# A change to a kernel

A Trainium2 kernel in raw Bass. Each change is traced through the code before it is run; then its result is given, and at the end why.

## The inputs

From the reference program:

~~~python
kernel_name = 'mk_recurrent_d1_jaxref_r8_d7aa6b'
~~~

The reference program's inputs, by name, type and shape:

~~~text
L0_attn_x: float32 [16, 512, 128]
L0_attn_conv_w: float32 [128, 1, 4]
L0_attn_conv_b: float32 [128]
L0_attn_W_r: float32 [128, 128]
L0_attn_b_r: float32 [128]
L0_attn_W_i: float32 [128, 128]
L0_attn_b_i: float32 [128]
L0_attn_log_a: float32 [128]
L0_attn_W_out: float32 [128, 128]
L0_attn_gamma: float32 [128]
L0_ffn_wqkv: float32 [2, 128, 1536]
L0_ffn_q_scale: float32 [2, 64]
L0_ffn_k_scale: float32 [2, 64]
L0_ffn_wo: float32 [2, 512, 128]
L0_ffn_ln_g: float32 [2, 128]
L0_ffn_ln_b: float32 [2, 128]
L0_ffn_w1: float32 [2, 128, 682]
L0_ffn_b1: float32 [2, 682]
L0_ffn_w2: float32 [2, 341, 128]
L0_ffn_b2: float32 [2, 128]
~~~

## The kernel

This version passes the check below. Parts that the changes do not touch are left out, as marked.

~~~python
from contextlib import ExitStack
import numpy as np
import concourse.bass as bass
from concourse import mybir
F32 = mybir.dt.float32
BF16 = mybir.dt.bfloat16
F32R = mybir.dt.float32r
ALU = mybir.AluOpType
ACT = mybir.ActivationFunctionType
AX = mybir.AxisListType.X
NB, L, D = 16, 512, 128
TPB = L // 128
NT = NB * TPB
# ... lines 14 to 23 left out
def program(nc, d, out):
    ctx = ExitStack()
    with ctx:
        def sb(name, shape, dt=F32):
            return ctx.enter_context(nc.sbuf_tensor(name, shape, dt))
        def sem(name):
            return ctx.enter_context(nc.semaphore(name))
        X = sb("X", [128, NB * L])
        A = sb("A", [128, NB * L])
        B = sb("B", [128, NB * L])
# ... lines 34 to 47 left out
        mv = sb("mv", [128, TPB, 2])
        rst = sb("rst", [128, TPB])
# ... lines 50 to 61 left out
        hsh = sb("hsh", [128, 2, L])
        side = sb("side", [128, 3, L])
        hT = sb("hT", [128, 2, 2, L], F32R)
        ps = ctx.enter_context(nc.psum_tensor("ps", [128, 8, 512], F32))
# ... lines 66 to 73 left out
        with ExitStack() as phase:
# ... lines 75 to 78 left out
            hxr = sp_("hxr", [128, 2, 2, 3, L], F32R)
# ... lines 80 to 86 left out
        xr = [side[:, 0, :], side[:, 1, :]]
        xnb = side[:, 2, :]
        wk = [side[:, 0, :], side[:, 1, :]]
        wraw = B[:, 0:3 * INNER]
        qs0, qs1 = B[:, 2048:2304], oT[:, 2, 0:256]
# ... lines 92 to 94 left out
        w1 = norm[:, L:L + 2 * HID]
        w2 = norm[:, 128:L].rearrange("p (j d) -> p j d", j=3)
        xe = [oT[:, 0, :], oT[:, 1, :]]
        ge = [oT[:, 2, :], oT[:, 3, :]]
# ... lines 99 to 102 left out
        def seq(buf, b):
            return buf[:, b * L:(b + 1) * L]
        def tiles(buf):
            return buf.rearrange("p (t d) -> p t d", t=TPB)
        def heads(buf):
            return buf.rearrange("p (h e) -> p h e", e=DH)
# ... lines 109 to 117 stand in the diff
            sem(n_) for n_ in ("s_idf", "s_tab", "s_qks", "s_mask", "s_wts", "s_w1", "s_w2", "s_gam", "s_wq1", "s_hsh", "s_h2", "s_xa"))
        s_wq0 = [sem(f"s_wq0{c}") for c in range(3)]
        s_vlo = [sem(f"s_vlo{t}") for t in range(TPB)]
        s_vhi = [sem(f"s_vhi{t}") for t in range(TPB)]
        s_out = [sem("s_out0"), sem("s_out1")]
        s_qkv, s_vm, s_sim, s_tpq, s_tpk, s_tpp, s_av = (
            sem(n_) for n_ in ("s_qkv", "s_vm", "s_sim", "s_tpq", "s_tpk", "s_tpp", "s_av"))
        s_wo, s_mu, s_va, s_tx, s_mmo, s_ug, s_ua, s_y, s_gr, s_gi, s_te, s_b1 = (
# ... lines 126 to 138 stand in the diff
            sem(n_) for n_ in ("s_hxf", "s_xf", "s_cv", "s_xi", "s_a2n", "s_hs", "s_osum", "s_eg", "s_em", "s_eo"))
        s_zero, s_nmr, s_nrm, s_add, s_tn, s_pn, s_hi, s_h, s_hnlo, s_a2, s_in, s_hxlo = (
            sem(n_) for n_ in ("s_zero", "s_nmr", "s_nrm", "s_add", "s_tn", "s_pn", "s_hi", "s_h", "s_hnlo", "s_a2", "s_in", "s_hxlo"))
        def tensor(e):
            def mm(o, lhsT, rhs, start=True, stop=True):
                return e.matmul(o, lhsT, rhs, start=start, stop=stop, skip_group_check=True)
            def ln_turn(b, bank):
                e.wait_ge(s_nrm, b + 1)
                for t in range(TPB):
                    k = e.transpose(ps[:, bank, t * 128:(t + 1) * 128], xnb[:, t * 128:(t + 1) * 128], idf[:])
                k.then_inc(s_tx, 1)
            def product(o, b, t, n):
                for j, (p, q) in enumerate(THREE):
                    k = mm(o, hT[:, b % 2, p, t * 128:(t + 1) * 128], wqkv[:, q, n * 512:(n + 1) * 512], j == 0, j == 2)
                return k
            def qk_proj(l, i):
                b, t = divmod(i, TPB)
# ... lines 156 to 163 stand in the diff
                product(ps[:, 1, :], b, t, 1).then_inc(s_qkv, 1)
            def v_proj(l, i):
                n = l * NT + i
                b, t = divmod(i, TPB)
                if i == 0:
                    e.wait_ge(s_wlo, 4 * l + 3)
                if i >= 4:
                    e.wait_ge(s_o, n - 3)
                elif i:
                    e.wait_ge(s_v, n)
                product(ps[:, 7, :], b, t, 2).then_inc(s_vm, 1)
            def side_free(l, i):
                if i in (3, 4):
                    e.wait_ge(s_b1g, l + 1)
                if (b := hit(i, 5)) is not None:
                    e.wait_ge(s_xadd, 2 * (l * NB + b) + 1)
                elif (b := hit(i, 7)) is not None:
                    e.wait_ge(s_xadd, 2 * (l * NB + b) + 2)
                elif (b := hit(i, 8)) is not None:
                    e.wait_ge(s_hc, l * NB + b + 1)
                elif (b := hit(i, 10)) is not None:
                    e.wait_ge(s_rv, l * NB + b + 1)
                elif l and (b := hit(i, 6)) is not None:
                    e.wait_ge(s_osq, b + 1)
            def turn_p(l, i):
                n = l * NT + i
                e.wait_ge(s_qk, min(n + 2, l * NT + NT))
                e.wait_ge(s_kt, min(n + 2, l * NT + NT))
# ... lines 192 to 208 left out
            def sims(l, i):
                n, t = l * NT + i, i % TPB
                e.wait_ge(s_qk, n + 1)
                e.wait_ge(s_kt, n + 1)
# ... lines 213 to 280 left out
            def up_gate(l, b, j):
                m, (o, n) = l * NB + b, CH[j]
                if b:
                    e.wait_ge(s_gl, 3 * (m - 1) + j + 1)
                elif j < 2:
                    e.wait_ge(s_e, 2 * (l + 1) * NT - 1 + j)
                else:
                    e.wait_ge(s_PT, (l + 1) * NT)
                three(l, b, 3 + j, HID + o, n).then_inc(s_ug, 1)
            def up_in(l, b, j):
# ... lines 291 to 293 left out
                elif j == 0:
                    e.wait_ge(s_wlo, 4 * (l + 1))
                    e.wait_ge(s_hnlo, m + 1)
                    e.wait_ge(s_t2, (l + 1) * NT)
# ... lines 298 to 305 left out
            def down(l, b):
                m = l * NB + b
                if b == 0:
                    e.wait_ge(s_w2lo, l + 1)
                if b:
                    e.wait_ge(s_xf, m)
                for j, (o, n) in enumerate(CH):
                    e.wait_ge(s_hxhi, 3 * m + j + 1)
# ... lines 314 to 319 left out
            def gates(b):
# ... lines 321 to 323 left out
                elif b == 2:
                    e.wait_ge(s_hc, NB)
                elif b == 3:
                    e.wait_ge(s_rv, NB)
                else:
                    e.wait_ge(s_ti, b)
                mm(ps[:, 7, :], wr[:, 0, :], cv[b % 2]).then_inc(s_gr, 1)
            def gates2(b):
                e.wait_ge(s_r, b + 1)
                mm(ps[:, 7, :], wr[:, 1, :], cv[b % 2]).then_inc(s_gi, 1)
            def end_turn(b):
                e.wait_ge(s_xf, NB + b + 1)
# ... lines 336 to 342 stand in the diff
                k.then_inc(s_te, 1)
            e.wait_ge(s_idf, 16)
            ln_turn(0, 2)
            qk_proj(0, 0)
            for l in range(DEPTH):
# ... lines 348 to 354 stand in the diff
                        side_free(l, i - 1)
                        rec_out(b, 2)
# ... lines 357 to 363 stand in the diff
                        extra = True
                    if 0 <= i - 4 < NT:
# ... lines 366 to 368 left out
                    if i == NT + 2:
                        up_in(l, 0, 0)
# ... lines 371 to 388 stand in the diff
                        e.wait_ge(s_o, l * NT + 4 * b + 2)
                        if l == 0 and b == 0:
                            e.wait_ge(s_wts, 32)
                            e.wait_ge(s_x, 3)
                        proj(l, b, 0, 2)
                    if (b := hit(i, 7)) is not None:
                        e.wait_ge(s_o, l * NT + 4 * b + 4)
                        proj(l, b, 1, 2)
                    if (b := hit(i, 8)) is not None:
# ... lines 398 to 404 stand in the diff
                            e.wait_ge(s_xf, NB)
# ... lines 406 to 411 stand in the diff
                        up(l, b)
                    if l == 0 and b < NB:
                        gates(b)
                    if b == 0:
                        up_in(l, 0, 2)
# ... lines 417 to 422 stand in the diff
                        gates2(b)
                    if b == 1:
                        if l == 0:
                            e.wait_ge(s_ti, 2)
                        mean(l, NB - 1, 7)
                    if b == 2:
                        if l == 0:
                            e.wait_ge(s_ti, 3)
# ... lines 431 to 433 left out
        def scalar(e):
            act = e.activation
            def ln_root(b):
                e.wait_ge(s_st, b + 1)
                act(rst[:], mv[:, :, 1], ACT.Ln, bias=eps_ln).then_inc(s_ln0, 1)
                e.wait_ge(s_ln0, b + 1)
# ... lines 440 to 445 stand in the diff
            def rec_root2(b):
                w = wk[b % 2]
# ... lines 448 to 451 left out
            def rec_square(b, bank):
# ... lines 453 to 455 left out
                act(xnb, ps[:, bank, :], ACT.Square).then_inc(s_osq, 1)
# ... lines 457 to 461 left out
            def rec_scale(b):
                e.wait_ge(s_rms, 1)
                e.wait_ge(s_oa, b + 1)
                for t in range(TPB):
                    a = A[:, b * L + t * 128:b * L + (t + 1) * 128]
                    k = act(a, a, ACT.Copy, scale=ro[:, b, t:t + 1])
                k.then_inc(s_s, 1)
            def log_var(l, b, bank):
                m = l * NB + b
                e.wait_ge(s_va, m + 1)
                act(rsd[:], ps[:, bank, :], ACT.Ln, bias=eps_ln).then_inc(s_rv, 1)
            def root_var(l, b):
                m = l * NB + b
                e.wait_ge(s_rv, m + 1)
                act(rsd[:], rsd[:], ACT.Exp, scale=-0.5).then_inc(s_rs, 1)
            def square_hc(l, b):
# ... lines 478 to 481 left out
                act(rsd[:], sq[:], ACT.Square).then_inc(s_sqh, 1)
            def square(l, i):
                n = l * NT + i
                e.wait_ge(s_qkv, n + 1)
                if n:
                    e.wait_ge(s_ss, n)
                act(heads(sqk[:]), ps[:, 0:2, :].rearrange("p i (h e) -> p (i h) e", e=DH), ACT.Square).then_inc(s_sq, 1)
            def norm_rt(l, i):
                n = l * NT + i
                e.wait_ge(s_ss, n + 1)
# ... lines 492 to 524 left out
            def keep_q(l, i):
# ... lines 526 to 529 left out
                act(qT[:], ps[:, 5, :].rearrange("p (c q) -> p c q", c=4), ACT.Copy).then_inc(s_qk, 1)
            def keep_o(l, i):
# ... lines 532 to 537 left out
                act(oT[:, :, t * 128:(t + 1) * 128], ps[:, 7, :].rearrange("p (c q) -> p c q", c=4),
                    ACT.Copy).then_inc(s_o, 1)
            def split_hn(l, b):
# ... lines 541 to 544 left out
                act(hnr[:, b % 2, 0, :], seq(B, b), ACT.Copy).then_inc(s_hnhi, 1)
            def gelu(l, b, j):
# ... lines 547 to 552 left out
                act(gl[j][0:n, :], ps[0:n, 3 + j, :], ACT.Gelu, bias=b1g[0:n, 1, j:j + 1]).then_inc(s_gl, 1)
            def split_hx(l, b, j):
# ... lines 555 to 558 left out
                elif b > 1:
                    e.wait_ge(s_y, m - 1)
                act(hxr[0:n, b % 2, 0, j, :], hxf[0:n, j, :], ACT.Copy).then_inc(s_hxhi, 1)
            def conv(b):
                if b == 1:
                    e.wait_ge(s_wo, 2 * NB)
                elif b:
                    e.wait_ge(s_xi, b - 1)
                act(cv[b % 2], seq(A, b), ACT.Identity, scale=cw[3], bias=CB).then_inc(s_cv0, 1)
            def gates(b):
                e.wait_ge(s_gr, b + 1)
                e.wait_ge(s_hnlo, b + 1)
                act(seq(B, b), ps[:, 7, :], ACT.Tanh, scale=0.5, bias=hbr).then_inc(s_r, 1)
            def gates2(b):
# ... lines 573 to 575 left out
                act(ti[b % 2], ps[:, 7, :], ACT.Tanh, scale=0.5, bias=hbi).then_inc(s_ti, 1)
            def end_turn(b):
                e.wait_ge(s_te, b + 1)
# ... lines 579 to 593 stand in the diff
                    e.preload_act_table_set(ATTN)
                for i in range(NT + 4):
                    if 0 <= i - 1 < NT:
                        keep_v(l, i - 1)
                    if 0 <= i - 3 < NT:
# ... lines 599 to 605 stand in the diff
                    if 0 <= i - 4 < NT:
                        keep_o(l, i - 4)
                    if 0 < i - 1 < NT:
# ... lines 609 to 629 stand in the diff
                        if (b := hit(i, 6)) is not None:
# ... lines 631 to 642 stand in the diff
                        act(w2r[:, 0, :, :], w2, ACT.Copy).then_inc(s_w2hi, 1)
                    if i == NT + 1:
# ... lines 645 to 650 left out
                    if l == 0 and i == NT + 1:
                        e.wait_ge(s_tx, NB)
                        conv(0)
                    if l == 0 and i == 9:
                        e.wait_ge(s_dcy, 1)
                        act(ez, ax, ACT.Exp, scale=-1.0).then_inc(s_ez, 1)
                    if l == 0 and i == 10:
                        e.wait_ge(s_dcy, 2)
                        act(lnu, u, ACT.Ln).then_inc(s_lnu, 1)
# ... lines 660 to 662 left out
                for b in range(NB + 3):
# ... lines 664 to 672 left out
                    if b + 1 < NB:
# ... lines 674 to 681 stand in the diff
                    if l == 0 and 3 <= b < 6:
                        c = b - 3
                        e.wait_ge(s_wq1, 16 * (c + 1))
# ... lines 685 to 690 stand in the diff
                            for j in range(3):
# ... lines 692 to 704 left out
        def vector(e):
            def ts(o, a, s1, s2, op0, op1):
                return e.tensor_scalar(o, a, s1, s2, op0, op1)
            def ts1(o, a, s1, op0):
                return e.tensor_scalar(o, a, s1, None, op0)
            def set_decay(part):
                if part == 0:
                    e.wait_ge(s_mask, 48)
                    ts1(nx, LA, -1.0, ALU.mult).then_inc(s_dk, 1)
# ... lines 714 to 716 left out
                if part == 1:
                    e.wait_ge(s_ez, 1)
                    ts1(u, ez, 1.0, ALU.add).then_inc(s_dcy, 1)
                    e.wait_ge(s_dcy, 2)
                    e.reciprocal(ru, u)
                    ts1(dd, u, -1.0, ALU.add).then_inc(s_dk, 1)
                    e.wait_ge(s_dk, 2)
                    e.tensor_tensor(dd, ez, dd, ALU.subtract).then_inc(s_dk, 1)
                if part == 2:
                    e.wait_ge(s_lnu, 1)
                    e.wait_ge(s_dk, 3)
                    e.scalar_tensor_tensor(dd, dd, ru, lnu, ALU.mult, ALU.add).then_inc(s_dk, 1)
                    e.wait_ge(s_dk, 4)
                    e.tensor_tensor(dd, dd, mx, ALU.add).then_inc(s_dk, 1)
                    e.wait_ge(s_dk, 5)
                    ts1(half, dd, -4.0, ALU.mult)
                    ts1(hbr, BR, 0.5, ALU.mult)
                    ts1(hbi, BI, 0.5, ALU.mult)
            def ln_stats(b):
                xb = tiles(xr[b % 2])
                e.wait_ge(s_xin[b % 2], 16 * (b // 2 + 1))
                for t in range(TPB):
                    k = e.bn_stats(st[:, t, :], xb[:, t, :])
                k.then_inc(s_bn, 1)
                e.wait_ge(s_bn, b + 1)
                if b:
                    e.wait_ge(s_nrm, b)
# ... lines 744 to 749 stand in the diff
                e.tensor_tensor(wqkv[:, 1, n], x, wqkv[:, 0, n].bitcast(F32), ALU.subtract).then_inc(s_wlo, 1)
            def set_tables(l, qs):
                qv = qs.rearrange("p (i s e) -> p i s e", i=2, s=2)
                e.wait_ge(s_tab, 16 * (l + 1))
                e.wait_ge(s_qks, 96 * (l + 1))
                for i in range(2):
                    for s in range(2):
                        k = e.tensor_tensor(tabl[:, i, :, s, :], tabl[:, i, :, s, :],
                                            qv[:, i, s, :].unsqueeze(1).to_broadcast([128, TPB, DH]), ALU.mult)
                k.then_inc(s_tabm, 1)
            def rotate(l, i, part):
                n, t = l * NT + i, i % TPB
                qk = ps[:, 0:2, :].rearrange("p i (h e) -> p i h e", e=DH)
                o1 = tq[i % 2].rearrange("p (i h e) -> p i h e", i=2, e=DH)
                o2 = t2.rearrange("p (i h e) -> p i h e", i=2, e=DH)
                if part == 2:
                    C = tabl[:, :, t, 0, :].unsqueeze(2).to_broadcast([128, 2, HEADS, DH])
                    if n > 1:
                        e.wait_ge(s_tpk, n - 1)
                    if n == NT:
                        e.wait_ge(s_hxf, 3 * NB)
                    e.tensor_tensor(o1, qk, C, ALU.mult).then_inc(s_t2, 1)
                    return
                S, s = tabl[:, :, t, 1, :], part
                if s == 0:
                    e.wait_ge(s_sq, n + 1)
                    if n:
                        e.wait_ge(s_add, n)
                    if i == 0:
                        e.wait_ge(s_tabm, l + 1)
                e.tensor_tensor(o2[:, :, :, 32 * s:32 * s + 32], qk[:, :, :, 32 - 32 * s:64 - 32 * s],
                                S[:, :, 32 * s:32 * s + 32].unsqueeze(2).to_broadcast([128, 2, HEADS, 32]),
                                ALU.mult)
            def norm_sum(l, i):
                n = l * NT + i
                e.wait_ge(s_sq, n + 1)
                e.tensor_reduce(sums[:, :, 0], heads(sqk[:]), AX, ALU.add).then_inc(s_ss0, 1)
                e.wait_ge(s_ss0, n + 1)
                if n:
                    e.wait_ge(s_rr0, n)
                e.tensor_reduce(ss[:], sums[:], AX, ALU.max).then_inc(s_ss, 1)
            def row_max(l, i, s):
# ... lines 792 to 796 left out
                e.tensor_reduce(nm[:, 4 * s:4 * s + 4], S4, AX, ALU.max, negate=True).then_inc(s_nm, 1)
# ... lines 798 to 828 left out
            def scale_hc(l, b):
# ... lines 830 to 833 left out
                e.tensor_tensor(hn, sq[:], rsd[:], ALU.mult).then_inc(s_hn, 1)
            def bias1(l):
# ... lines 836 to 841 left out
                e.tensor_tensor(b1g[0:85, :, 2:3], b1s[0:85, :, 2:3], given[0:85, :, 2:3], ALU.add).then_inc(s_b1g, 1)
            def rec_root(b):
                w = wk[b % 2]
                e.wait_ge(s_a2, b + 1)
                e.tensor_tensor(w, w, one.to_broadcast([128, L]), ALU.min).then_inc(s_a2n, 1)
            def rec_scan(b):
                a, r = seq(A, b), seq(B, b)
                e.wait_ge(s_in, b + 1)
                e.tensor_tensor_scan(a, r, a, 0.0, ALU.mult, ALU.add).then_inc(s_hs, 1)
            def rec_sum(b):
                e.wait_ge(s_osq, b + 1)
                e.tensor_reduce(ro[:, b, :], tiles(xnb), AX, ALU.add).then_inc(s_osum, 1)
            def rec_gamma(b, bank):
# ... lines 855 to 857 left out
                e.tensor_tensor(tiles(seq(A, b)), tiles(ps[:, bank, :]), gam[:].unsqueeze(1).to_broadcast([128, TPB, 128]),
                                ALU.mult).then_inc(s_oa, 1)
            def hidden(l, b, j):
# ... lines 861 to 864 left out
                e.wait_ge(s_gl, 3 * m + j + 1)
                if m % NB:
                    e.wait_ge(s_hxlo, 3 * (m - 1) + j + 1)
                e.scalar_tensor_tensor(hxf[0:n, j, :], ps[0:n, j, :], b1g[0:n, 0, j:j + 1], gl[j][0:n, :],
                                       ALU.add, ALU.mult).then_inc(s_hxf, 1)
            def down_add(l, b):
                x = seq(X, b)
                e.wait_ge(s_y, l * NB + b + 1)
                e.scalar_tensor_tensor(x, ps[:, 6, :], lcol(l, 2), x, ALU.add, ALU.add).then_inc(s_xf, 1)
            def conv(b):
                x, y = seq(A, b), cv[b % 2]
                for q, j in enumerate((2, 1, 0)):
                    if q:
                        e.wait_ge(s_cv, 3 * b + q)
                    else:
                        e.wait_ge(s_cv0, b + 1)
                    e.scalar_tensor_tensor(y[:, 3 - j:], x[:, :L - 3 + j], cw[j], y[:, 3 - j:], ALU.mult, ALU.add).then_inc(s_cv, 1)
            def gates2(b):
# ... lines 883 to 908 stand in the diff
                for i in range(NT + 4):
                    if 0 <= i - 3 < NT:
                        invert(l, i - 3, 0)
                    if (b := hit(i, 8)) is not None:
                        proj_add(l, b, 1, 2)
                    if l == 0:
                        if (b := hit(i, 6)) is not None:
                            proj_add(l, b, 0, 2)
                        if (b := hit(i, 9)) is not None:
                            centre(l, b, 2)
# ... lines 919 to 938 stand in the diff
                            rec_sum(b)
                        if (b := hit(i, 9)) is not None:
# ... lines 941 to 954 stand in the diff
                    if l and (b := hit(i, 5)) is not None:
                        proj_add(l, b, 0, 2)
                    if i < NT and (i or not l):
                        norm_sum(l, i)
# ... lines 959 to 971 stand in the diff
                        conv(0)
                    if l and i == NT + 3:
                        rec_sum(NB - 1)
                if l == 0:
                    e.wait_ge(s_gam, 16)
                    ts1(gam[:], gam[:], 0.5, ALU.mult).then_inc(s_gh, 1)
                proj_add(l, NB - 1, 1, 2)
                scale_hc(l, NB - 2)
                for b in range(NB + 3):
                    if b < NB:
                        for j in range(3):
                            hidden(l, b, j)
# ... lines 984 to 997 stand in the diff
                    if b == 1:
# ... lines 999 to 1003 left out
        def gpsimd(e):
            def tt(o, a, b_, op):
                return e.tensor_tensor(o, a, b_, op)
            def add_qk(l, i):
                n = l * NT + i
                r1 = tq[i % 2]
                e.wait_ge(s_t2, n + 1)
                tt(r1[:], r1[:], t2[:], ALU.add).then_inc(s_add, 1)
            def scale_qk(l, i):
# ... lines 1013 to 1016 left out
                tt(v, v, rr[:].unsqueeze(2).to_broadcast([128, 16, DH]), ALU.mult).then_inc(s_tn, 1)
            def normalise(l, i, s):
                n = l * NT + i
                g = slice(4 * s, 4 * s + 4)
                e.wait_ge(s_rd, 2 * n + s + 1)
                tt(P[:, g, :], P[:, g, :], rden[:, g].unsqueeze(2).to_broadcast([128, 4, 128]), ALU.mult).then_inc(s_pn, 1)
            def ln_apply(b):
# ... lines 1024 to 1047 stand in the diff
                e.wait_ge(s_dec, b + 1)
                if b == 0:
                    e.wait_ge(s_hxf, 3 * NB)
                elif b > 1:
                    e.wait_ge(s_in, b - 1)
                tt(w, r, r, ALU.mult).then_inc(s_a2, 1)
            def rec_input(b):
                a = seq(A, b)
                e.wait_ge(s_rt, b + 1)
                tt(a, a, wk[b % 2], ALU.mult).then_inc(s_in, 1)
            def split_hn(l, b):
                m = l * NB + b
                e.wait_ge(s_hnhi, m + 1)
                tt(hnr[:, b % 2, 1, :], seq(B, b), hnr[:, b % 2, 0, :].bitcast(F32), ALU.subtract).then_inc(s_hnlo, 1)
            def split_hx(l, b, j):
                m, n = l * NB + b, CH[j][1]
                e.wait_ge(s_hxhi, 3 * m + j + 1)
                tt(hxr[0:n, b % 2, 1, j, :], hxf[0:n, j, :], hxr[0:n, b % 2, 0, j, :].bitcast(F32),
                   ALU.subtract).then_inc(s_hxlo, 1)
            def no_tile():
                e.memset(kT[:, :, 0:64], 0.0)
                e.memset(Vs[0:64, 0, :], 0.0).then_inc(s_zero, 1)
# ... lines 1070 to 1096 stand in the diff
                    if 0 <= i - 1 < NT:
                        scale_qk(l, i - 1)
# ... lines 1099 to 1108 stand in the diff
                    if 0 <= b - 1 < NB:
                        for j in range(3):
# ... lines 1111 to 1113 left out
                    if l == 0 and b == 9:
                        shift_hi(1, 0)
                        shift_lo(1, 0)
        def sync(e):
            def load_x(b, buf, k):
                e.dma_start(tiles(buf), xd[b]).then_inc(s_xin[k], 16)
            def load_tables(l, qs):
                qv = qs.rearrange("p (i s e) -> p i s e", i=2, s=2)
                e.dma_start(tabl[:], d["tab"]).then_inc(s_tab, 16)
                for i, n in enumerate(("q_scale", "k_scale")):
                    e.dma_start(qv[:, i, 0, :], d[n][l].partition_broadcast(128)).then_inc(s_qks, 16)
                    e.dma_start(qv[:, i, 1, 0:32], d[n][l, 32:64].partition_broadcast(128)).then_inc(s_qks, 16)
                    e.dma_start(qv[:, i, 1, 32:64], d[n][l, 0:32].partition_broadcast(128)).then_inc(s_qks, 16)
# ... lines 1127 to 1130 left out
            def shift_rows(o, x, landed):
                e.dma_start(o[0:64, :], x[0:64, :]).then_inc(landed, 16)
                e.dma_start(o[64:128, 1:L], x[64:128, 0:L - 1]).then_inc(landed, 16)
            def shift_h(l, b):
                m = l * NB + b
                if l == 0:
# ... lines 1137 to 1147 stand in the diff
                    e.dma_start(seq(A, b), seq(X, b)).then_inc(s_xa, 16)
            def shift_h2(l, b):
                m = l * NB + b
                e.wait_ge(s_xadd, 2 * m + 2)
                if b == 0:
                    e.wait_ge(s_w2lo, l + 1)
# ... lines 1154 to 1156 left out
                shift_rows(h2, seq(X, b), s_h2)
            def shift_v(l, i):
                n, t = l * NT + i, i % TPB
                m = n // TPB
# ... lines 1161 to 1166 left out
                    e.dma_start(Vs[0:64, t, :], Vn[64:128, t - 1, :]).then_inc(s_vlo[t], 16)
                e.dma_start(Vs[64:128, t, :], Vn[0:64, t, :]).then_inc(s_vhi[t], 16)
# ... lines 1169 to 1179 stand in the diff
                e.dma_start(t_[:], d[n]).then_inc(s_wts, 16)
# ... lines 1181 to 1200 stand in the diff
                    for c in range(3):
                        if c:
                            e.wait_ge(s_wlo, 4 + c)
                        e.dma_start(oT[:, 2, :], d["wqkv"][:, 1, c * 512:(c + 1) * 512]).then_inc(s_wq1, 16)
                    e.wait_ge(s_wlo, 7)
                    load_tables(1, qs1)
                    for b in range(2):
                        shift_h(1, b)
# ... lines 1209 to 1211 left out
                else:
                    e.wait_ge(s_wo, 4 * NB)
                    for b in range(2):
                        load_x(b, xe[b], b)
                    for b in range(NB):
                        e.wait_ge(s_eo, b + 1)
                        e.dma_start(od[b], tiles(ge[b % 2])).then_inc(s_out[b % 2], 16)
                        if b + 2 < NB:
                            load_x(b + 2, xe[b % 2], b % 2)
# ... lines 1221 to 1238 left out
def constants():
# ... lines 1240 to 1257 left out
    first = ok & (k >= 64)
# ... lines 1259 to 1294 left out
~~~

## The check

Each version is built for the chip and then run in the instruction-level simulator with its race detector on. The run must end, and the outputs must be finite and agree with the reference within bounds. A version can fail by a data race, a semaphore race, a deadlock, NaN or inf, wrong values, a read of memory that it has not written, or a refusal by the build. The simulator fills memory that was never written with NaN and refuses most reads of bytes that still belong to an earlier tile.

## Change 1, to the kernel above

~~~diff
--- before.py
+++ after.py
@@ -109,9 +109,10 @@
         def hit(i, first):
             b, r = divmod(i - first, 4)
             return b if r == 0 and 0 <= b < NB else None
-        def due(i, first, start):
+        def due(i, first, ramp):
             b = hit(i, first)
-            return ([0] if i == start else []) + ([b] if b else [])
+            return [c for c in ramp if ramp[c] == i] + ([b] if b is not None and b not in ramp else [])
+        STATS, ROOT, NORM, TURN, SHIFT = {1: 0, 2: 2}, {1: 1, 2: 3}, {1: 1, 2: 4}, {1: 2, 2: 6}, {1: 3, 2: 7}
         HALF = (slice(0, 64), 0), (slice(64, 128), 1)
         s_xin = [sem("s_xin0"), sem("s_xin1")]
         s_idf, s_tab, s_qks, s_mask, s_wts, s_w1, s_w2, s_gam, s_wq1, s_hsh, s_h2, s_xa = (
@@ -126,13 +127,13 @@
             sem(n_) for n_ in ("s_wo", "s_mu", "s_va", "s_tx", "s_mmo", "s_ug", "s_ua", "s_y", "s_gr", "s_gi", "s_te", "s_b1"))
         s_sq, s_rr0, s_rr, s_PT, s_v, s_qk, s_o, s_e = (
             sem(n_) for n_ in ("s_sq", "s_rr0", "s_rr", "s_PT", "s_v", "s_qk", "s_o", "s_e"))
-        s_x, s_sqh, s_rv, s_rs, s_ln0, s_ln, s_ez, s_lnu, s_whi, s_hnhi, s_gl, s_r, s_ti, s_w2hi, s_hxhi, s_cv0 = (
+        s_x, s_sqh, s_rv, s_rs, s_ln0, s_ln, s_ez, s_lnu, s_whi, s_hnhi, s_gl, s_r, s_ti, s_w2hi, s_hxhi, s_cv0, s_h0hi = (
             sem(n_) for n_ in ("s_x", "s_sqh", "s_rv", "s_rs", "s_ln0", "s_ln", "s_ez", "s_lnu", "s_whi",
-                               "s_hnhi", "s_gl", "s_r", "s_ti", "s_w2hi", "s_hxhi", "s_cv0"))
+                               "s_hnhi", "s_gl", "s_r", "s_ti", "s_w2hi", "s_hxhi", "s_cv0", "s_h0hi"))
         s_dec, s_rt0, s_rt, s_osq, s_rms0, s_rms, s_s, s_th = (
             sem(n_) for n_ in ("s_dec", "s_rt0", "s_rt", "s_osq", "s_rms0", "s_rms", "s_s", "s_th"))
-        s_cst, s_tabm, s_t2, s_ss0, s_ss, s_nm, s_rd, s_kt, s_wlo, s_w2lo = (
-            sem(n_) for n_ in ("s_cst", "s_tabm", "s_t2", "s_ss0", "s_ss", "s_nm", "s_rd", "s_kt", "s_wlo", "s_w2lo"))
+        s_cst, s_tabm, s_t2, s_ss0, s_ss, s_nm, s_rd, s_kt, s_wlo, s_w2lo, s_h0 = (
+            sem(n_) for n_ in ("s_cst", "s_tabm", "s_t2", "s_ss0", "s_ss", "s_nm", "s_rd", "s_kt", "s_wlo", "s_w2lo", "s_h0"))
         s_bn, s_st, s_dcy, s_dk, s_xadd, s_hc, s_hn, s_b1g, s_gh, s_oa = (
             sem(n_) for n_ in ("s_bn", "s_st", "s_dcy", "s_dk", "s_xadd", "s_hc", "s_hn", "s_b1g", "s_gh", "s_oa"))
         s_hxf, s_xf, s_cv, s_xi, s_a2n, s_hs, s_osum, s_eg, s_em, s_eo = (
@@ -156,8 +157,10 @@
                 n = l * NT + i
                 if i == 0:
                     e.wait_ge(s_wlo, 4 * l + 2)
-                if t == 0:
-                    e.wait_ge(s_h, l * NB + b + 1)
+                if n == 0:
+                    e.wait_ge(s_h0, 2)
+                elif t == 0:
+                    e.wait_ge(s_h, l * NB + b)
                 if n:
                     e.wait_ge(s_t2, n)
                 product(ps[:, 0, :], b, t, 0)
@@ -336,7 +339,7 @@
                 if b == 0:
                     e.wait_ge(s_rv, 2 * NB)
                 else:
-                    e.wait_ge(s_eg, b)
+                    e.wait_ge(s_eo, b)
                 x = seq(X, b)
                 for t in range(TPB):
                     k = e.transpose(ps[:, 7, t * 128:(t + 1) * 128], x[:, t * 128:(t + 1) * 128], idf[:])
@@ -348,7 +351,7 @@
                 if l:
                     e.wait_ge(s_ti, NB)
                 for i in range(NT + 4):
-                    if 0 < i < NT:
+                    if l < i < NT:
                         qk_proj(l, i)
                     extra = False
                     if l and (b := hit(i, 6)) is not None:
@@ -357,7 +360,7 @@
                         extra = True
                     if 0 < i - 2 < NT:
                         turn_qk(l, i - 2)
-                    if l == 0 and (b := hit(i, -4)) is not None:
+                    for b in due(i, -4, {0: -1, **TURN}) if l == 0 else ():
                         e.wait_ge(s_x, b)
                         side_free(l, i - 1)
                         ln_turn(b, 2)
@@ -371,18 +374,16 @@
                         up_in(l, 0, 1)
                     if 0 <= i - 3 < NT:
                         turn_p(l, i - 3)
-                    if i == NT + 2:
-                        up_gate(l, 0, 0)
-                        up_gate(l, 0, 1)
                     if i == NT + 3:
-                        up_gate(l, 0, 2)
-                    if i == 2:
+                        for j in range(3):
+                            up_gate(l, 0, j)
+                    if i == 3:
                         bias1(l)
                     if i >= 5:
                         if not extra:
                             side_free(l, i - 1)
                         elif l == 0:
-                            e.wait_ge(s_x, hit(i, -4) + 1)
+                            e.wait_ge(s_x, hit(i, -4) + 1 if i > 7 else 3)
                         elif hit(i, 10) is not None:
                             e.wait_ge(s_osq, hit(i, 6) + 1)
                     if (b := hit(i, 5)) is not None:
@@ -398,7 +399,7 @@
                         mean(l, b, 2)
                     if (b := hit(i, 10)) is not None:
                         var(l, b, 2)
-                    if i < NT:
+                    if i < NT and (i != 1 or l == 0):
                         v_proj(l, i)
                     if i == 1:
                         if l:
@@ -406,6 +407,8 @@
                             e.wait_ge(s_gl, 3 * NB)
                             e.wait_ge(s_hxf, 3 * NB)
                         turn_qk(l, 0)
+                        if l:
+                            v_proj(l, 1)
                         sims(l, 0)
                 for b in range(NB + 3):
                     if 0 < b < NB:
@@ -417,6 +420,8 @@
                     if l == 0 and b == NB - 1:
                         e.wait_ge(s_hxf, 3 * NB - 1)
                         qk_proj(1, 0)
+                    if l == 0 and b == NB:
+                        qk_proj(1, 1)
                     if 0 <= b - 1 < NB:
                         down(l, b - 1)
                     if l == 0 and b < NB:
@@ -440,6 +445,8 @@
                 act(rst[:], rst[:], ACT.Exp, scale=-0.5).then_inc(s_ln, 1)
             def ln_keep(b, bank):
                 e.wait_ge(s_tx, b + 1)
+                if b == 0:
+                    e.wait_ge(s_h0, 2)
                 act(seq(X, b), ps[:, bank, :], ACT.Copy).then_inc(s_x, 1)
             def rec_decay(b):
                 act(seq(B, b), seq(B, b), ACT.Exp, scale=half, bias=half).then_inc(s_dec, 1)
@@ -579,15 +586,20 @@
                 if b > 1:
                     e.wait_ge(s_out[b % 2], 16 * (b // 2))
                 act(ge[b % 2], ps[:, 7, :], ACT.Tanh, scale=0.5).then_inc(s_th, 1)
+            def first_shift():
+                act(hT[64:128, 0, :, 0:1], hsh[64:128, :, 0:1], ACT.Copy).then_inc(s_h0hi, 1)
+                e.wait_ge(s_tx, 1)
+                act(hT[0:64, 0, 0, :], ps[0:64, 2, :], ACT.Copy).then_inc(s_h0hi, 1)
+                act(hT[64:128, 0, 0, 1:L], ps[64:128, 2, 0:L - 1], ACT.Copy).then_inc(s_h0hi, 1)
             e.preload_act_table_set(ATTN)
             e.wait_ge(s_cst, 1)
             ln_root(0)
             for c in range(3):
                 if c == 2:
-                    ln_keep(0, 2)
+                    first_shift()
                 e.wait_ge(s_wq0[c], 16)
                 act(wqkv[:, 0, c * 512:(c + 1) * 512], wraw[:, c * 512:(c + 1) * 512], ACT.Copy).then_inc(s_whi, 1)
-            ln_root(1)
+            ln_keep(0, 2)
             square(0, 0)
             for l in range(DEPTH):
                 if l:
@@ -599,7 +611,7 @@
                         exps(l, i - 3, 1)
                     if 0 < i - 2 < NT:
                         keep_q(l, i - 2)
-                    if 0 < i < NT:
+                    if l < i < NT:
                         square(l, i)
                     if (b := hit(i, 11)) is not None:
                         log_var(l, b, 2)
@@ -609,21 +621,23 @@
                         norm_rt(l, i - 1)
                     if i == 0:
                         norm_rt(l, 0)
+                        if l:
+                            square(l, 1)
                     if l == 0:
                         if (b := hit(i, 11)) is not None:
                             root_var(l, b)
-                        if (b := hit(i, -4)) is not None:
+                        for b in due(i, -4, {0: -1, **TURN}):
                             ln_keep(b, 2)
                         if (b := hit(i, 10)) is not None:
                             square_hc(l, b)
-                        if (b := hit(i, -6)) is not None and b > 1:
+                        for b in due(i, -6, {0: -1, **ROOT}):
                             ln_root(b)
                     else:
-                        for b in due(i, -4, 0):
+                        for b in due(i, -4, {0: 1, 1: 2}):
                             rec_decay(b)
                         if (b := hit(i, 12)) is not None:
                             root_var(l, b)
-                        for b in due(i, 1, 2):
+                        for b in due(i, 1, {0: 3}):
                             rec_root2(b)
                         if (b := hit(i, 9)) is not None:
                             square_hc(l, b)
@@ -631,12 +645,12 @@
                             rec_square(b, 2)
                     if i == 1:
                         keep_q(l, 0)
-                    if i == 3:
+                    if i == 5:
                         e.wait_ge(s_w1, 16 * (l + 1))
                         if l == 0:
                             e.wait_ge(s_mask, 48)
                         act(w1r[:, 0, :], w1, ACT.Copy, scale=lcol(l, 0)).then_inc(s_whi, 1)
-                    if i == 5:
+                    if i == 6:
                         e.wait_ge(s_w2, 16 * (l + 1))
                         if l:
                             e.wait_ge(s_y, NB)
@@ -674,8 +688,6 @@
                         split_hn(l, b + 1)
                     if b < NB:
                         gelu(l, b, 2)
-                    if l == 0 and b + 1 < NB:
-                        conv(b + 1)
                     if l and b == NB - 1:
                         for j in range(3):
                             split_hx(l, b, j)
@@ -685,6 +697,8 @@
                         act(wqkv[:, 0, c * 512:(c + 1) * 512], oT[:, 2, :], ACT.Copy).then_inc(s_whi, 1)
                     if l == 0 and b < NB:
                         gates(b)
+                        if b + 1 < NB:
+                            conv(b + 1)
                         if b == NB - 1:
                             e.wait_ge(s_ua, 3 * NB)
                             square(1, 0)
@@ -744,6 +758,18 @@
                 for t in range(TPB):
                     k = e.bn_aggr(mv[:, t, :], st[:, t, :])
                 k.then_inc(s_st, 1)
+            def first_norm():
+                e.wait_ge(s_ln, 1)
+                for t in range(TPB):
+                    k = ts(xnb[:, t * 128:(t + 1) * 128], tiles(xr[0])[:, t, :], mv[:, t, 0:1], rst[:, t:t + 1],
+                           ALU.subtract, ALU.mult)
+                k.then_inc(s_nrm, 1)
+            def first_rest():
+                e.wait_ge(s_h0hi, 2)
+                e.tensor_tensor(hT[0:64, 0, 1, :], ps[0:64, 2, :], hT[0:64, 0, 0, :].bitcast(F32), ALU.subtract).then_inc(s_h0, 1)
+                e.wait_ge(s_h0hi, 3)
+                e.tensor_tensor(hT[64:128, 0, 1, 1:L], ps[64:128, 2, 0:L - 1], hT[64:128, 0, 0, 1:L].bitcast(F32),
+                                ALU.subtract).then_inc(s_h0, 1)
             def split_wqkv(l, c, x):
                 n = slice(c * 512, (c + 1) * 512)
                 e.wait_ge(s_whi, 4 * l + c + 1)
@@ -883,26 +909,27 @@
                 e.wait_ge(s_ti, b + 1)
                 e.scalar_tensor_tensor(seq(A, b), ti[b % 2], 1.0, cv[b % 2], ALU.add, ALU.mult).then_inc(s_xi, 1)
             def end_out(b):
-                g = ge[b % 2]
+                g, y = ge[b % 2], ps[:, 7, :]
                 e.wait_ge(s_th, b + 1)
-                e.scalar_tensor_tensor(g, g, 1.0, ps[:, 7, :], ALU.add, ALU.mult).then_inc(s_eg, 1)
+                e.scalar_tensor_tensor(y, g, 1.0, y, ALU.add, ALU.mult).then_inc(s_eg, 1)
                 e.wait_ge(s_eg, b + 1)
                 e.wait_ge(s_s, b + 1)
-                e.tensor_tensor(g, g, seq(A, b), ALU.mult).then_inc(s_em, 1)
+                e.tensor_tensor(y, y, seq(A, b), ALU.mult).then_inc(s_em, 1)
                 e.wait_ge(s_em, b + 1)
                 e.wait_ge(s_xin[b % 2], 16 * (NB // 2 + b // 2 + 1))
-                e.tensor_tensor(g, g, xe[b % 2], ALU.add).then_inc(s_eo, 1)
+                e.tensor_tensor(g, y, xe[b % 2], ALU.add).then_inc(s_eo, 1)
             for i, v in enumerate((1.0, LN_EPS, RMS_EPS, 8 * LN2, -LN2, 1.0 / D)):
                 e.memset(cst[:, i:i + 1], v)
             e.memset(sums[:, :, 1], 1e-24)
             e.memset(h2[64:128, 0:1], 0.0)
             e.memset(hsh[64:128, :, 0:1], 0.0).then_inc(s_cst, 1)
             ln_stats(0)
+            first_norm()
             for c in range(2):
                 split_wqkv(0, c, wraw[:, c * 512:(c + 1) * 512])
+            first_rest()
+            set_tables(0, qs0)
             split_wqkv(0, 2, wraw[:, 1024:1536])
-            set_tables(0, qs0)
-            ln_stats(1)
             for p in range(3):
                 rotate(0, 0, p)
             for l in range(DEPTH):
@@ -919,20 +946,20 @@
                     else:
                         if (b := hit(i, 13)) is not None:
                             scale_hc(l, b)
-                        for b in due(i, -2, 2):
+                        for b in due(i, -2, {0: 3, 1: 4}):
                             rec_root(b)
                     if 0 < i - 2 < NT:
                         keep_k(l, i - 2)
                     if i == 1:
                         keep_k(l, 0)
-                    if i == 3:
+                    if i == 4:
                         bias1(l)
                     if 0 <= i - 3 < NT:
                         invert(l, i - 3, 1)
                     if l == 0:
                         if (b := hit(i, 12)) is not None:
                             scale_hc(l, b)
-                        if (b := hit(i, -7)) is not None and b > 1:
+                        for b in due(i, -7, {0: -1, 1: -1, 2: -1}):
                             ln_stats(b)
                     else:
                         if (b := hit(i, 8)) is not None:
@@ -941,14 +968,14 @@
                             centre(l, b, 2)
                         if (b := hit(i, 6)) is not None:
                             rec_gamma(b, 2)
-                        for b in due(i, 3, 4):
+                        for b in due(i, 3, {0: 5}):
                             rec_scan(b)
-                    if 0 < i < NT:
+                    if l < i < NT:
                         rotate(l, i, 0)
                         rotate(l, i, 1)
                     if 0 < i - 2 < NT:
                         row_max(l, i - 2, 0)
-                    if 0 < i < NT:
+                    if l < i < NT:
                         rotate(l, i, 2)
                     if 0 < i - 2 < NT:
                         row_max(l, i - 2, 1)
@@ -959,13 +986,16 @@
                     if i == 1:
                         row_max(l, 0, 0)
                         row_max(l, 0, 1)
+                    if l == 0:
+                        for b in [c for c in STATS if STATS[c] == i]:
+                            ln_stats(b)
                     if l == 0 and 9 <= i < 12:
                         set_decay(i - 9)
-                    if i == 4:
+                    if i == 6:
                         e.wait_ge(s_whi, 4 * l + 4)
                         e.scalar_tensor_tensor(w1r[:, 1, :], w1, lcol(l, 0), w1r[:, 0, :].bitcast(F32),
                                                ALU.mult, ALU.subtract).then_inc(s_wlo, 1)
-                    if i == 6:
+                    if i == 7:
                         e.wait_ge(s_w2hi, l + 1)
                         e.tensor_tensor(w2r[:, 1, :, :], w2, w2r[:, 0, :, :].bitcast(F32), ALU.subtract).then_inc(s_w2lo, 1)
                     if l == 0 and i == NT + 2:
@@ -984,14 +1014,19 @@
                         if l == 0 and b == NB - 1:
                             for p in range(3):
                                 rotate(1, 0, p)
+                            down_add(0, NB - 2)
                             norm_sum(1, 0)
+                            rotate(1, 1, 0)
+                            rotate(1, 1, 1)
+                            down_add(0, NB - 1)
+                            rotate(1, 1, 2)
                         if l == 0 and b + 1 < NB:
                             conv(b + 1)
                     if l == 0 and 3 <= b < 6:
                         split_wqkv(1, b - 3, oT[:, 2, :])
                     if l == 0 and b == 6:
                         set_tables(1, qs1)
-                    if 0 <= b - 1 < NB:
+                    if 0 <= b - 1 < (NB if l else NB - 2):
                         down_add(l, b - 1)
                     if l == 0 and b < NB:
                         gates2(b)
@@ -1024,24 +1059,23 @@
                 xb = tiles(xr[b % 2])
                 e.wait_ge(s_ln, b + 1)
                 tt(nmr[:], mv[:, :, 0], rst[:], ALU.mult).then_inc(s_nmr, 1)
-                e.wait_ge(s_nmr, 2 * b + 1)
+                e.wait_ge(s_nmr, 2 * b - 1)
                 e.tensor_scalar(nmr[:], nmr[:], -1.0, None, ALU.mult).then_inc(s_nmr, 1)
-                e.wait_ge(s_nmr, 2 * b + 2)
-                if b:
-                    e.wait_ge(s_tx, b)
+                e.wait_ge(s_nmr, 2 * b)
+                e.wait_ge(s_tx, b)
                 for t in range(TPB):
                     k = e.tensor_scalar(xnb[:, t * 128:(t + 1) * 128], xb[:, t, :], rst[:, t:t + 1], nmr[:, t:t + 1],
                                         ALU.mult, ALU.add)
                 k.then_inc(s_nrm, 1)
             def shift_hi(l, b):
                 m = l * NB + b
-                e.wait_ge(s_hsh, 32 * (m + 1))
+                e.wait_ge(s_hsh, 32 * m)
                 if m > 1:
                     e.wait_ge(s_vm, 4 * m - 4)
                 e.tensor_scalar(hT[:, b % 2, 0, :], hsh[:, b % 2, :], 1.0, 0.0, ALU.mult, ALU.add).then_inc(s_hi, 1)
             def shift_lo(l, b):
                 m = l * NB + b
-                e.wait_ge(s_hi, m + 1)
+                e.wait_ge(s_hi, m)
                 tt(hT[:, b % 2, 1, :], hsh[:, b % 2, :], hT[:, b % 2, 0, :].bitcast(F32), ALU.subtract).then_inc(s_h, 1)
             def rec_a2(b):
                 w, r = wk[b % 2], seq(B, b)
@@ -1070,27 +1104,23 @@
             for l in range(DEPTH):
                 if l == 0:
                     no_tile()
-                    ln_apply(0)
-                    shift_hi(0, 0)
-                    shift_lo(0, 0)
-                    ln_apply(1)
                 for i in range(NT + 4):
                     if 0 <= i - 3 < NT:
                         normalise(l, i - 3, 0)
-                    if l and (b := hit(i, 2)) is not None:
+                    for b in due(i, 2, {0: 4}) if l else ():
                         rec_input(b)
                     if 0 <= i - 3 < NT:
                         normalise(l, i - 3, 1)
                     if l == 0:
-                        if (b := hit(i, -5)) is not None and b > 1:
+                        for b in due(i, -5, {0: -1, 1: -1, 2: NORM[2]}):
                             ln_apply(b)
-                        if (b := hit(i, -3)) is not None:
+                        for b in due(i, -3, {0: -1, **SHIFT}):
                             shift_hi(l, b)
                             shift_lo(l, b)
                     else:
                         if (b := hit(i, -4)) is not None:
                             shift_hi(l, b)
-                        if (b := hit(i, -3)) is not None and b > 1:
+                        for b in due(i, -3, {0: -1, 1: 3}):
                             rec_a2(b)
                         if (b := hit(i, -1)) is not None:
                             shift_lo(l, b)
@@ -1099,10 +1129,12 @@
                     if l and i == 1:
                         e.wait_ge(s_y, NB)
                         no_tile()
-                        rec_a2(0)
-                        rec_a2(1)
                     if i < NT:
                         add_qk(l, i)
+                    if l and i == 1:
+                        rec_a2(0)
+                    if l == 0 and i == NORM[1]:
+                        ln_apply(1)
                     if i == NT + 1:
                         split_hn(l, 0)
                 for b in range(NB + 3):
@@ -1137,11 +1169,12 @@
                     e.wait_ge(s_x, b + 1)
                 else:
                     e.wait_ge(s_xf, b + 1)
+                if m > 1:
+                    e.wait_ge(s_hsh, 32 * (m - 1))
+                if m > 2:
+                    e.wait_ge(s_h, m - 2)
                 if m:
-                    e.wait_ge(s_hsh, 32 * m)
-                if m > 1:
-                    e.wait_ge(s_h, m - 1)
-                shift_rows(hsh[:, b % 2, :], seq(X, b), s_hsh)
+                    shift_rows(hsh[:, b % 2, :], seq(X, b), s_hsh)
                 if l == 0:
                     if b:
                         e.wait_ge(s_xa, 16 * b)
@@ -1169,11 +1202,10 @@
             load_x(0, xr[0], 0)
             e.dma_start(idf[:], d["idf"]).then_inc(s_idf, 16)
             for c in range(3):
+                if c == 2:
+                    load_tables(0, qs0)
                 e.dma_start(wraw[:, c * 512:(c + 1) * 512], d["wqkv"][:, 0, c * 512:(c + 1) * 512]).then_inc(s_wq0[c], 16)
-            load_tables(0, qs0)
             load_x(1, xr[1], 1)
-            e.wait_ge(s_cst, 1)
-            shift_h(0, 0)
             for t_, n in ((idb, "idb"), (mask, "mask"), (cols, "cols")):
                 e.dma_start(t_[:], d[n]).then_inc(s_mask, 16)
             for t_, n in ((wo, "wo"), (wr, "wr")):
@@ -1181,20 +1213,20 @@
             load_w1(0)
             load_w2(0)
             e.dma_start(gam[:], d["gamma"].partition_broadcast(128)).then_inc(s_gam, 16)
-            for b in range(2):
-                e.wait_ge(s_nrm, b + 1)
-                load_x(b + 2, xr[b], b)
+            e.wait_ge(s_nrm, 1)
+            load_x(2, xr[0], 0)
+            shift_h(0, 0)
             for l in range(DEPTH):
                 for i in range(NT + 4):
                     if 0 <= i - 1 < NT:
                         shift_v(l, i - 1)
                     if (b := hit(i, 8)) is not None:
                         shift_h2(l, b)
-                    if (b := hit(i, -6 if l else -4)) is not None and b > l:
+                    for b in due(i, -6, {0: -1, 1: -1}) if l else due(i, -4, {0: -1, **TURN}):
                         shift_h(l, b)
-                    if l == 0 and (b := hit(i, -4)) is not None and 1 < b < NB - 2:
-                        e.wait_ge(s_nrm, b + 1)
-                        load_x(b + 2, xr[b % 2], b % 2)
+                        if l == 0 and b < NB - 2:
+                            e.wait_ge(s_nrm, b + 1)
+                            load_x(b + 2, xr[b % 2], b % 2)
                 shift_h2(l, NB - 1)
                 if l == 0:
                     e.wait_ge(s_wo, 2 * NB)
~~~

### Trace

1. Hunks in order.
- `due` takes a ramp dict; the STATS, ROOT, NORM, TURN and SHIFT tables are added, with TURN `{1: 2, 2: 6}`.
- Semaphores `s_h0hi` and `s_h0` are added.
- `qk_proj` waits `s_h0` for n = 0, and `s_h` one lower elsewhere.
- `end_turn` waits `s_eo`.
- PE loop: `l < i`, the ramped `ln_turn` into bank 2, `up_gate` gathered at NT+3, `bias1` at 3, a new `s_x` formula, `v_proj(1,1)` moved, `qk_proj(1,1)` early.
- Scalar: `first_shift`, a wait in `ln_keep`, ramped keeps and roots, w1 and w2 splits later, `conv` moved.
- Vector: `first_norm`, `first_rest`, `end_out` in PSUM bank 7, ramps, layer-1 rotations and `down_add` moved.
- GpSimd: counts one lower, ramps, early calls removed.
- Sync: `shift_rows` is skipped for m = 0, the `s_cst` wait is gone, loads are reordered.

2. `due` and `hit` by hand. `hit(i,-4)` fires at i = 4b-4, so formerly b=1 was at 0, b=2 at 4, b=3 at 8. With `{0: -1, **TURN}`: b=0 never, b=1 at i=2, b=2 at i=6, b=3 at i=8. PE and scalar use the same table, so `ln_turn(b)` and `ln_keep(b)` share trips.

3. First sequence. Vector `first_norm` waits `s_ln` 1, writes `xnb` and raises `s_nrm` to 1. PE `ln_turn(0, 2)` waits `s_nrm` 1, fills bank 2 and raises `s_tx`. Scalar `first_shift` copies the zero column from `hsh`; scalar waited `s_cst` first, so the memset is seen. It then waits `s_tx` 1. Could vector and scalar collide in bank 2? At `s_h0hi` 2 vector reads partitions 0:64 while scalar may read 64:128. The Trainium skill's PSUM page says different quadrants of one bank do not collide. Vector reads 64:128 only at 3, and `ln_keep(0,2)` waits `s_h0` 2 before reading the whole bank. That is ordered.

4. Is all of `hT` slot 0 written before `qk_proj(0,0)`? High part: rows 0:64 whole, rows 64:128 columns 1:L, plus column 0. Low part: the same two blocks from `first_rest`, with column 0 from `first_shift`. `s_h0` 2 follows `s_h0hi` 3, which follows the column copy on the same scalar queue. Complete. The new operands each have one PSUM input and start at partition 0 or 64 on both inputs, which is legal.

5. Lowered counts. m=1: `shift_rows` brings `s_hsh` to 32, `shift_hi` waits 32·1, and `s_hi` 1 lets `shift_lo` raise `s_h` to 1. PE for b=1, t=0 waits `s_h` 1. m=3 reuses hsh slot 1: `s_h` ≥ 1 shows m=1 was read, and `s_hsh` ≥ 64 shows earlier DMAs landed in full. m=16: `qk_proj(1,0)` waits `s_h` 16, which is what `shift_lo(1,0)` gives. The counts agree.

6. `s_cst` removed from sync: who orders the `hsh` zero column for GpSimd's `shift_hi`? GpSimd's `ln_apply(1)` waits `s_ln` 2, raised by scalar after its `s_cst` wait. Closed by `e.wait_ge(s_ln, b + 1)`.

7. Ramp for b=1. `ln_stats(1)` on vector at i=0 needs `s_nrm` 1 (first_norm). `ln_root(1)` on scalar is at i=1; `ln_apply(1)` on GpSimd at i=1 waits `s_nmr` 1, 2 and `s_tx` 1. `ln_turn(1)` on PE at i=2 waits `s_x` 1 and `s_nrm` 2, and `ln_keep(1)` on scalar at i=2 raises `s_x` to 2. This advances. Sync's `load_x(3)` follows `s_nrm` 2, so xr[1] is free.

8. Ramp for b=2. `ln_stats(2)` is at vector i=2, `ln_root(2)` at scalar i=3, `ln_apply(2)` at GpSimd i=4, `ln_turn(2)` at PE i=6 and `ln_keep(2)` at scalar i=6. So the third increment of `s_x` now comes from scalar trip 6, after `s_tx` 3 from PE trip 6. Which PE waits expect `s_x` 3 before that?

9. PE trip i=5. `if i >= 5` with `extra` false calls `side_free(0, 4)`, which waits `s_b1g` 1. Vector's `bias1` is at i=4 and PE's at i=3, so that wait can be met. Next, `hit(5, 5)` is divmod(0, 4), giving b=0. The kept lines after the hunk are:
`e.wait_ge(s_o, l * NT + 4 * b + 2)`, `if l == 0 and b == 0:`, `e.wait_ge(s_wts, 32)`, `e.wait_ge(s_x, 3)`, `proj(l, b, 0, 2)`.
The hunk ends at line 388, the `hit(i, 5)` test, and the next begins at 398, so `e.wait_ge(s_x, 3)` is unchanged.

10. Can `s_x` reach 3 otherwise? The printed increments are in `ln_keep` alone. `shift_h` waits `s_x, b + 1` and `ln_turn`'s caller waits `s_x, b`, which fits one increment per sequence. By trip 5 scalar has run `ln_keep(0)` and `ln_keep(1)`, so the value is 2. `ln_keep(2)` waits `s_tx` 3. The printed increment is the `k.then_inc(s_tx, 1)` of `ln_turn(2)`, which PE issues in trip 6, behind the blocked wait. In the old schedule both the turn and the keep of b=2 were at i=4, one trip earlier, so the same constant was met.

11. The companion formula, `hit(i, -4) + 1 if i > 7 else 3`, sits in the `i >= 5` block and its ramp case serves i=6, after `ln_turn(2)`. It is consistent there but does nothing for the trip-5 wait. Could `s_o` matter? Trip 5 needs `s_o` 2, given by `keep_o(0,1)` in scalar trip 5 after `av` work; it resolves, leaving `s_x`.

12. What follows the block: PE never issues `proj(0,0,0,2)`, vector waits in `proj_add` for it, scalar reaches trip 6 and starves. No other engine can raise `s_tx`.

13. Remaining places, briefly. `end_out` now writes fp32 into bank 7, and `end_turn` waits `s_eo` b, so reuse of the bank is ordered. `up_gate` for j<2 only moves later. In layer 1, `down_add(0, 15)` precedes `rotate(1, 1, 2)`, and the deciding waits of `down` are partly left out. All of these lie after the stop. Whether `bias1` shares bank 2 is left out, but its order between turn 1 and turn 2 is kept.

14. Weighing: nothing before PE trip 5 shows an unordered access, and the wait there closes a cycle between PE and scalar on every schedule. Forecast: the run is expected to stop in layer 0, with PE on `s_x` ≥ 3 at value 2 and scalar later on `s_tx` ≥ 3 at value 2.

Verdict before the run: it deadlocks (chance of passing: 4 in 100).

### Result

The version deadlocked.

~~~text
DeadlockException: Deadlock detected!
simulate(): machine quiescent with 40 timeline(s) still parked — deadlock:
  core 0 I-12258: parked on SemWait { wait: SyncWait { sync_type: semaphore, id: 128, ant_name: Some("s_vm"), wait_mode: sem_ge_imm, wait_value: Some(6), wait_reg: None }, receive_overhead_ns: 4 }
  core 0 I-18145: parked on SemWait { wait: SyncWait { sync_type: semaphore, id: 134, ant_name: Some("s_wo"), wait_mode: sem_ge_imm, wait_value: Some(1), wait_reg: None }, receive_overhead_ns: 11 }
  core 0 I-22830: parked on SemWait { wait: SyncWait { sync_type: semaphore, id: 185, ant_name: Some("s_rd"), wait_mode: sem_ge_imm, wait_value: Some(8), wait_reg: None }, receive_overhead_ns: 35 }
  core 0 I-24609: parked on SemWait { wait: SyncWait { sync_type: semaphore, id: 150, ant_name: Some("s_v"), wait_mode: sem_ge_imm, wait_value: Some(6), wait_reg: None }, receive_overhead_ns: 0 }
  core 0 I-346: parked on SemWait { wait: SyncWait { sync_type: semaphore, id: 154, ant_name: Some("s_x"), wait_mode: sem_ge_imm, wait_value: Some(3), wait_reg: None }, receive_overhead_ns: 29 }
[cut]
~~~

## Trying a fix

Step 9 found it; steps 10 and 12 close the cycle. I-346 is PE on `s_x` 3. `s_vm` 6, `s_wo` 1, `s_rd` 8 and `s_v` 6 wait behind it. TURN sets it off; the bank's last keep before trip 5 gives 2, which the wait must name.

~~~diff
--- before.py
+++ after.py
@@ -391,5 +391,5 @@
                         if l == 0 and b == 0:
                             e.wait_ge(s_wts, 32)
-                            e.wait_ge(s_x, 3)
+                            e.wait_ge(s_x, 2)
                         proj(l, b, 0, 2)
                     if (b := hit(i, 7)) is not None:
~~~

`ln_keep(1)` raises `s_x` to 2 in scalar trip 2, so the PE can pass, and that keep has finished reading bank 2 before `proj(0, 0, 0, 2)` writes it. Turn 2 follows in trip 6 behind `s_xadd` 1, and its keep is awaited by the `else 3` case. The remaining risk is a hidden fault in what never ran: the layer-1 rotations before `down_add(0, NB - 1)`, or left-out waits on lowered or moved counts. Chance of passing: 85 in 100.

The patched version passed the check.

The run confirms that a count of 2 lets the whole program end correctly in the simulator; the patched version was not run on a chip. The patch cures the fault and keeps the ramp whole. It adds no order: the `s_o` wait before it, for a count raised in scalar trip 5, already follows `ln_keep(1)`. The literal 2 must still be checked by hand if `TURN` moves again. No run tested any other hunk alone.

## Why change 1 failed

Rule, from the code: a wait cannot stand on a queue ahead of the instruction that its increment depends on. Before the change, turn and keep of sequence 2 stood at i = 4, so the same constant was met by trip 5. A chip would hang too: the Trainium skill's page on debugging hangs names unsatisfiable semaphore waits as a cause.

The trace in hindsight. The forecast was right. Steps 8 to 10 decided it.

Step 14 misplaces one wait in "scalar later on `s_tx` ≥ 3 at value 2". In trip 6 `keep_v(l, i - 1)` precedes `ln_keep`, and what it likely waits for is `s_vm` 6, which only the unissued `v_proj(0, 5)` could supply. The cycle between the two queues stands all the same.

Step 13 left the waits of `down` and the bank of `bias1` open on left-out lines. The failing run stopped before the layer-1 work; the patched version's pass meets it in the simulator. No second fault showed.

To carry over. When a change delays an increment or moves a wait earlier, list every wait on that semaphore, whether the diff touches it or not, and check for each whether the needed increment depends, directly or through other queues, on an instruction later on the wait's own queue.
